# A change to a kernel

A Trainium2 kernel in raw Bass. Each change is traced through the code before it is run; then its result is given, and at the end why.

## The inputs

From the reference program:

~~~python
kernel_name = 'mk_xattn_seq_d1_seqx_r8_ac7d20'
_drawn_inputs = setup_inputs
def setup_inputs(seed: int=0):
    np.random.seed(seed)
    _w = jnp.asarray
    def _rec_inputs():
        import jax
        import jax.numpy as jnp
        _rk = jax.random.key(seed)
        x = -0.0002928 + 1 * jax.random.normal(jax.random.fold_in(_rk, 1), (16, 64, 256), jnp.float32)
        _lenS = 64 - jax.random.randint(jax.random.fold_in(_rk, 7), (16,), 0, max(1, 64 // 4) + 1, jnp.int32)
        _lenS2 = 64 - jax.random.randint(jax.random.fold_in(_rk, 8), (16,), 0, max(1, 64 // 4) + 1, jnp.int32)
        _ctx_2048P = jax.random.normal(jax.random.fold_in(_rk, 11), (16, 16, 256), jnp.float32)
        _ctx_2048c = jax.random.dirichlet(jax.random.fold_in(_rk, 511), 0.3 * jnp.ones((16,), jnp.float32), (16, 64))
        _ctx_2048t = jnp.einsum('bsk,bkd->bsd', _ctx_2048c, _ctx_2048P)
        _ctx_2048t = _ctx_2048t * jax.lax.rsqrt(jnp.mean(jnp.square(_ctx_2048t)) + 1e-12) * 0.953939
        ctx_2048 = -1.39393e-06 + 0.999914 * (_ctx_2048t + 0.3 * jax.random.normal(jax.random.fold_in(_rk, 611), (16, 64, 256), jnp.float32))
        return (x, ctx_2048)
    x, ctx_2048 = _rec_inputs()
    def _L0_xattn_setup():
        import jax, jax.numpy as jnp
        import numpy as np
        N, C, S, S2, H, CTX = (4, 64, 256, 256, 8, 64)
        EPS = 1e-05
        key = jax.random.key(seed)
        ks = jax.random.split(key, 6)
        sd = lambda fan: 1.0 / np.sqrt(fan)
        return {'input': jax.random.normal(ks[0], (N, C, S), jnp.float32), 'context': jax.random.normal(ks[1], (N, CTX, S2), jnp.float32), 'gamma': jnp.ones((C,), jnp.float32), 'beta': jnp.zeros((C,), jnp.float32), 'Wq': jax.random.normal(ks[2], (C * H, C), jnp.float32) * sd(C), 'bq': jnp.zeros((C * H,), jnp.float32), 'Wkv': jax.random.normal(ks[3], (C * H * 2, CTX), jnp.float32) * sd(CTX), 'bkv': jnp.zeros((C * H * 2,), jnp.float32), 'Wo': jax.random.normal(ks[4], (C, C * H), jnp.float32) * sd(C * H), 'bo': jnp.zeros((C,), jnp.float32)}
    _L0_xattn_all = _L0_xattn_setup()
    _L0_xattn_in = {k: v for k, v in _L0_xattn_all.items() if k in ('gamma', 'beta', 'Wq', 'bq', 'Wkv', 'bkv', 'Wo', 'bo')}
    del _L0_xattn_all
    return {'x': x, 'ctx_2048': ctx_2048, 'L0_xattn_gamma': _L0_xattn_in['gamma'], 'L0_xattn_beta': _L0_xattn_in['beta'], 'L0_xattn_Wq': _L0_xattn_in['Wq'], 'L0_xattn_bq': _L0_xattn_in['bq'], 'L0_xattn_Wkv': _L0_xattn_in['Wkv'], 'L0_xattn_bkv': _L0_xattn_in['bkv'], 'L0_xattn_Wo': _L0_xattn_in['Wo'], 'L0_xattn_bo': _L0_xattn_in['bo']}
def setup_inputs(seed=0):
    import zlib
    import numpy as np
    out = dict(_drawn_inputs(seed))
    spreads = {'L0_xattn_gamma': (1.0, 0.2),
     'L0_xattn_beta': (0.0, 0.1),
     'L0_xattn_bq': (0.0, 0.1),
     'L0_xattn_bkv': (0.0, 0.1),
     'L0_xattn_bo': (0.0, 0.1)}
    factors = {}
    for name, (base, spread) in spreads.items():
        noise = np.random.default_rng([zlib.crc32(name.encode()), seed]).standard_normal(out[name].shape)
        drawn = base * np.exp(spread * noise) if base else spread * noise
        out[name] = jnp.asarray(drawn.astype(out[name].dtype))
    for name, factor in factors.items():
        out[name] = (out[name] * factor).astype(out[name].dtype)
    return out
~~~

## The kernel

This version passes the check below. Parts that the changes do not touch are left out, as marked.

~~~python
import concourse.bass as bass
import concourse.mybir as mybir
from concourse.alu_op_type import AluOpType as ALU
from contextlib import ExitStack
N, C, S, H = 16, 64, 256, 8
P = 128
KT = S // P
PAIRS = H // 2
EPS = 1e-5
DIRECT = 2
LO_ON_VECTOR = tuple(range(N * H - 11, N * H, 2))
# ... lines 12 to 18 stand in the diff
W_BO = W_BV + H
W_GAMMA, W_BETA = W_BO + 1, W_BO + 2
W_COLS = W_BETA + 1
def xattn_program(nc, x_in, x_tiles_in, ctx_in, ctx_flat_in, wq_in, wk_in, w_in, out):
    fp32, fp32r, fp16 = mybir.dt.float32, mybir.dt.float32r, mybir.dt.float16
    ACT = mybir.ActivationFunctionType
    X = mybir.AxisListType.X
    stack = ExitStack()
    with stack:
        def sb(name, shape, dt):
            return stack.enter_context(nc.sbuf_tensor(name, shape, dt))
        def ps(name, shape):
            return stack.enter_context(nc.psum_tensor(name, shape, fp32))
        def sem(name):
            return stack.enter_context(nc.semaphore(name))
        x_raw = sb("x_raw", [C, N, S], fp32)
        ctx_raw = sb("ctx_raw", [P, N, S], fp32)
        w_sb = sb("w_sb", [P, W_COLS], fp32)
        xn = sb("xn", [C, N, S], fp32)
        x_all = sb("x_all", [P, N, S], fp32r)
        c_all = sb("c_all", [P, N, S], fp32r)
        a_hi = sb("a_hi", [P, H, 2 * C], fp32r)
        a_lo = sb("a_lo", [P, H, 2 * C], fp32r)
        b_w = sb("b_w", [P, 2, H * C], fp32r)
        bo2 = sb("bo2", [P, 1], fp32)
        x_res = sb("x_res", [P, N, P], fp32)
        x_seq = sb("x_seq", [P, 2, 2, S], fp32r)
# ... lines 46 to 49 left out
        t_a = sb("t_a", [P, 2, H, S], fp32r)
        t_b = sb("t_b", [P, 2, H, S], fp32r)
        neg_max = sb("neg_max", [P, 2, H, KT], fp32)
        neg_max_rows = sb("neg_max_rows", [H * KT, 2, P], fp32r)
        p_full = sb("p_full", [P, 2, KT * S], fp32)
        b_sb = p_full[:, 0, :]
        wk_sb = p_full[0:C, 1, :].rearrange("p (h c) -> p h c", h=H)
        p_hi = sb("p_hi", [P, 4, KT, S], fp16)
        wq_bq = p_hi[0:C].rearrange("p b t s -> p (b t s)").bitcast(fp32).rearrange("p (h c) -> p h c", h=H)
        p_lo = sb("p_lo", [P, 4, KT, S], fp16)
        inv_sum = sb("inv_sum", [P, 2, 4], fp32)
        z_n = sb("z_n", [P, 2, KT, H * C], fp32)
        ctx_spread = z_n[:].rearrange("p q t k -> p (q t k)")
# ... lines 63 to 72 left out
        var = sb("var", [P, N], fp32)
        root = sb("root", [P, N], fp32)
# ... lines 75 to 81 stand in the diff
        top = sb("top", [1, 2], fp32)
        warm = sb("warm", [1, 1], fp32)
        u_bound = sb("u_bound", [1, 1], fp32)
        u_unscale = sb("u_unscale", [P, 1], fp32)
        u_scale = sb("u_scale", [P, 1], fp32)
        ps_max = ps("ps_max", [P, 2, KT * S])
        ps_sc = ps("ps_sc", [P, 2, KT * S])
        ps_z = ps("ps_z", [P, 2, 512])
        ps_t = ps("ps_t", [P, 2 * S])
# ... lines 91 to 106 stand in the diff
        dma_cmax = [sem(f"dma_cmax{b}") for b in range(2)]
        dma_cseq = [sem(f"dma_cseq{b}") for b in range(2)]
        dma_negmax = [sem(f"dma_negmax{b}") for b in range(2)]
        dma_out = [sem(f"dma_out{b}") for b in range(2)]
        pe_t, pe_s1, pe_s2, pe_av = sem("pe_t"), sem("pe_s1"), sem("pe_s2"), sem("pe_av")
        pe_u, pe_mt, pe_y = sem("pe_u"), sem("pe_mt"), sem("pe_y")
        act_thi, act_phi, act_p = sem("act_thi"), sem("act_phi"), sem("act_p")
        dve_tlo, dve_max, dve_inv, dve_zn = sem("dve_tlo"), sem("dve_max"), sem("dve_inv"), sem("dve_zn")
        dve_ulo, dve_y = sem("dve_ulo"), sem("dve_y")
        act_uhi, act_mt = sem("act_uhi"), sem("act_mt")
        pool_plo, pool_z4, dve_z2, pool_z1 = sem("pool_plo"), sem("pool_z4"), sem("dve_z2"), sem("pool_z1")
        block = stack.enter_context(nc.Block())
        def need(eng, s, count):
            if not (isinstance(count, int) and count <= 0):
                eng.wait_ge(s, count)
        def at(n, h, shift):
            dn, head = divmod(h + shift, H)
            seq = n + dn
            if isinstance(seq, int) and not 0 <= seq < N:
                return None
            return seq, dn, head
        def peeled_step(n, h, at_n, at_h):
# ... lines 129 to 138 stand in the diff
            i = m * H + head
            by_vector = sum(j <= i for j in LO_ON_VECTOR) if isinstance(i, int) else 0
            if isinstance(i, int) and i in LO_ON_VECTOR:
                eng.wait_ge(dve_plo, by_vector)
            else:
                need(eng, pool_plo, i + 1 - by_vector)
        def t_banks(turn):
# ... lines 146 to 189 stand in the diff
            def step(n, half, par, h):
                if h == 3 and (e := at(n, 0, -2 * H)):
                    m, dn, _ = e
                    need(sp, dve_y, m + 1)
                    sp.dma_start(out[:, bass.ds(m, 1), :], x_res[:, bass.ds(m, 1), :]).then_inc(dma_out[par], 16)
                if h == 1 and (e := at(n, 0, H)):
# ... lines 196 to 203 stand in the diff
                    m, dn, _ = e
# ... lines 205 to 214 stand in the diff
                if h == 6 and (e := at(n, 0, H)):
                    m, dn, _ = e
                    q = (par + dn) % 2
# ... lines 218 to 224 stand in the diff
        def _(pe):
            mm = nc.tensor.matmul
            def products_a(bank):
                for h in range(bank * H // 2, (bank + 1) * H // 2):
                    col = h % (H // 2) * 2 * C
                    last = mm(ps_max[:, bank, col:col + 2 * C].rearrange("p (d c) -> p d c", d=2), wq_bq[:, h, :],
                              wk_sb[:, h:h + 1, :].broadcast_to([C, 2, C]), start=True, stop=True)
                last.then_inc(pe_a, 1)
# ... lines 233 to 236 left out
            pe.wait_ge(dve_stats, N)
            for a in range(2):
                last = mm(ps_m[:, a * N:(a + 1) * N], mean_w[:], stats[:, :, 1 + 3 * a], start=True, stop=True)
# ... lines 240 to 259 stand in the diff
                    m, dn, first = e
                    q, bank = (par + dn) % 2, first // 2 % 2
                    if first == 0:
                        need(pe, dve_ulo, 2 * (m + 1))
                    need(pe, dve_zn, m * PAIRS + first // 2 - 1)
                    if isinstance(m, int):
                        lo_done(pe, m, first)
                    lo_done(pe, m, first + 1)
                    for head in (first, first + 1):
                        buf = head % 4
                        for qt in range(KT):
                            qs = slice(qt * P, (qt + 1) * P)
                            z0 = (qt * 2 + head % 2) * Z_W
                            for kt in range(KT):
# ... lines 274 to 276 left out
                                last = mm(ps_z[:, bank, z0:z0 + Z_W], p_lo[:, buf, kt, qs], u_h, start=False, stop=(kt == KT - 1))
                        last.then_inc(pe_av, 1)
                if h % 2 == 0 and (e := at(n, h, T_AHEAD)):
# ... lines 280 to 294 left out
                    for k in range(2):
                        mm(bank[:, k * S:(k + 1) * S], a_hi[:, head + k, :], x_seq[:, q, 0, :], start=True, stop=False)
                        last = mm(bank[:, k * S:(k + 1) * S], a_lo[:, head + k, :], x_seq[:, q, 1, :], start=False, stop=True)
                    last.then_inc(pe_t, 1)
                if e := at(n, h, 0):
# ... lines 300 to 310 left out
                    for kt in range(KT):
                        keys = slice(kt * P, (kt + 1) * P)
                        mm(ps_sc[:, bank, kt * S:(kt + 1) * S], c_seq[:, par, 0, keys], t_a[:, par, head, :], start=True, stop=False)
                        last = mm(ps_sc[:, bank, kt * S:(kt + 1) * S], c_seq[0:C + 1, par, 1, keys], t_b[0:C + 1, par, head, :],
                                  start=False, stop=True)
                    last.then_inc(pe_s2, 1)
                if e := at(n, h, MAX_AHEAD):
                    m, dn, head = e
# ... lines 319 to 325 stand in the diff
                            need(pe, dma_cmax[q], 16 * (fills(half, par, dn) - 1))
                    if head % 2 == 0:
                        need(pe, act_thi, m * PAIRS + head // 2 + 1)
                    need(pe, dve_max, m * H + head - 1)
                    for qt in range(KT):
                        last = mm(ps_max[:, bank, qt * S:(qt + 1) * S], t_a[:, q, head, qt * P:(qt + 1) * P], c_m,
                                  start=True, stop=True)
                    last.then_inc(pe_s1, 1)
                if h == 1 and (e := at(n, 0, -2 * H)):
                    m, dn, _ = e
# ... lines 336 to 339 left out
                    if at(n, 0, 0):
                        need(pe, dve_ulo, 2 * (n + 1))
                    nc.tensor.transpose(ps_m[:, 0:P], z_1[:].rearrange("p t c -> p (t c)"), ident[:]).then_inc(pe_y, 1)
                if e := u_step(n, h):
# ... lines 344 to 383 stand in the diff
                def hi(to, rows):
                    nc.scalar.activation(to[:, bank * H // 2:(bank + 1) * H // 2, :].rearrange("p h c -> p (h c)"), ps_max[rows, bank, :],
                                         ACT.Copy, scale=C ** -0.5).then_inc(act_ahi, 1)
                act.wait_ge(pe_a, bank + 1)
# ... lines 388 to 417 stand in the diff
                    need(act, pe_t, m * PAIRS + head // 2 + 1)
                    need(act, pe_s2, (m - 2) * H + head + 2)
                    nc.scalar.activation(t_a[:, (par + dn) % 2, head:head + 2, :].rearrange("p h s -> p (h s)"),
                                         t_bank(m * PAIRS + head // 2), ACT.Copy).then_inc(act_thi, 1)
                if e := at(n, h, 0):
                    m, dn, head = e
                    buf = head % 4
                    scores = ps_sc[:, head % 2, :]
                    need(act, pe_s2, m * H + head + 1)
                    need(act, pe_av, m * H + head - 3)
                    nc.scalar.activation(p_hi[:, buf, :, :].rearrange("p t s -> p (t s)"), scores, ACT.Exp).then_inc(act_phi, 1)
                    lo_done(act, m, head - 2)
                    nc.scalar.activation(p_full[:, head % 2, :], scores, ACT.Exp).then_inc(act_p, 1)
                if e := u_step(n, h):
                    m, dn, kt = e
                    q = (par + dn) % 2
                    need(act, pe_u, 2 * m + kt + 1)
                    need(act, pe_av, (m - 1) * H)
                    if isinstance(m, int):
                        need(act, pool_u1, 1)
                    nc.scalar.activation(u_hi[:, q, kt, :, 0:C], ps_m[:].rearrange("p (h c) -> p h c", h=H), ACT.Copy).then_inc(act_uhi, 1)
                if h == 5 and (e := at(n, 0, H)):
                    m, dn, _ = e
                    q = (par + dn) % 2
# ... lines 442 to 450 stand in the diff
            nc.gpsimd.memset(mean_w[:], 1.0 / (2 * P)).then_inc(pool_const, 1)
            nc.gpsimd.memset(ones_row[:], 1.0).then_inc(pool_const, 1)
# ... lines 453 to 456 left out
            nc.gpsimd.memset(a_lo[C:P].bitcast(fp32), 0.0).then_inc(pool_a0, 1)
# ... lines 458 to 492 stand in the diff
                    need(pool, act_p, m * H + head + 1)
                    need(pool, pe_av, m * H + head - 3)
                    nc.gpsimd.tensor_tensor(p_lo[:, buf, :, :].rearrange("p t s -> p (t s)"), p_full[:, head % 2, :],
                                            p_hi[:, buf, :, :].rearrange("p t s -> p (t s)"), ALU.subtract).then_inc(pool_plo, 1)
                if h == 3 and (e := at(n, 0, -H)) and not last_sequence(e[0]):
                    m, dn, _ = e
                    z = z_n[:, (par + dn) % 2, :, :]
                    need(pool, dve_zn, (m + 1) * PAIRS)
                    need(pool, dve_z2, m)
                    nc.gpsimd.tensor_tensor(z_4[:], z[:, :, 0:4 * C], z[:, :, 4 * C:8 * C], ALU.add).then_inc(pool_z4, 1)
                if h == 6 and (e := at(n, 0, -H)) and not last_sequence(e[0]):
                    m, dn, _ = e
# ... lines 505 to 511 stand in the diff
            def chain(instruction):
# ... lines 513 to 528 stand in the diff
                    heads = slice(bank * H // 2, (bank + 1) * H // 2)
                    nc.vector.scalar_tensor_tensor(out=a_lo[to, heads, :].rearrange("p h c -> p (h c)"), in0=ps_max[to, bank, :],
                                                   scalar=C ** -0.5, in1=hi[:, heads, :].bitcast(fp32).rearrange("p h c -> p (h c)"),
                                                   op0=ALU.mult, op1=ALU.subtract).then_inc(dve_alo, 1)
            nc.vector.memset(x_seq[C:P, :, 1, :].bitcast(fp32), 1.0).then_inc(dve_ones, 1)
            nc.vector.memset(c_seq[C:P, :, 1, :].bitcast(fp32), 1.0).then_inc(dve_ones, 1)
            nc.vector.memset(b_w[C:P, 1, :].bitcast(fp32), 0.0).then_inc(dve_ones, 1)
            for n in range(N):
                if n % CHUNK == 0:
                    dve.wait_ge(dma_xt[n // CHUNK], 16)
                nc.vector.bn_stats(stats[:, n, :], x_res[:, n, :]).then_inc(dve_stats, 1)
            a_low(0)
            dve.wait_ge(pe_mean, 1)
            chain(nc.vector.tensor_reduce(mu[:], ps_m[:, 0:2 * N].rearrange("p (a n) -> p n a", a=2), X, ALU.add))
            mu2 = mu[:].rearrange("p (n a) -> p n a", a=1).broadcast_to([P, N, 2])
            parts = stats[:].rearrange("p n (a k) -> p n a k", a=2)
            chain(nc.vector.tensor_tensor(dev[:], parts[:, :, :, 1], mu2, ALU.subtract))
# ... lines 546 to 552 stand in the diff
            dve.wait_ge(act_root, 1)
# ... lines 554 to 587 stand in the diff
                    need(dve, act_thi, m * PAIRS + head // 2 + 1)
                    nc.vector.tensor_tensor(t_b[0:C, q, head:head + 2, :].rearrange("p h s -> p (h s)"),
                                            t_bank(m * PAIRS + head // 2)[0:C, :],
                                            t_a[0:C, q, head:head + 2, :].bitcast(fp32).rearrange("p h s -> p (h s)"),
                                            ALU.subtract).then_inc(dve_tlo, 1)
                z_step = at(n, h, -AV_BEHIND) if h % 2 == 0 else None
# ... lines 594 to 610 left out
                if h == 5 and (e := at(n, 0, -H)):
                    m, dn, _ = e
# ... lines 613 to 618 left out
                    nc.vector.tensor_tensor(z_2[:], z_4[:, :, 0:2 * C], z_4[:, :, 2 * C:4 * C], ALU.add).then_inc(dve_z2, 1)
                    if last_sequence(m):
                        need(dve, dve_z2, m + 1)
                        need(dve, pe_y, m)
                        nc.vector.tensor_tensor(z_1[:], z_2[:, :, 0:C], z_2[:, :, C:2 * C], ALU.add).then_inc(dve_z1, 1)
                if h == 1 and (e := at(n, 0, -2 * H)):
# ... lines 625 to 632 stand in the diff
                if e := u_step(n, h):
                    m, dn, kt = e
                    q = (par + dn) % 2
                    need(dve, act_uhi, 2 * m + kt + 1)
                    nc.vector.tensor_tensor(u_lo[:, q, kt, :, :], ps_m[:].rearrange("p (h c) -> p h c", h=H), u_hi[:, q, kt, :, 0:C],
                                            ALU.subtract).then_inc(dve_ulo, 1)
                if isinstance(n, int) and n * H + h in LO_ON_VECTOR:
                    dve.wait_ge(act_p, n * H + h + 1)
# ... lines 641 to 649 stand in the diff
    import concourse.bacc as bacc
    from concourse.bass_utils import run_bass_kernel_spmd
    def heads(w):
# ... lines 653 to 678 left out
~~~

## The check

Each version is built for the chip and then run in the instruction-level simulator with its race detector on. The run must end, and the outputs must be finite and agree with the reference within bounds. A version can fail by a data race, a semaphore race, a deadlock, NaN or inf, wrong values, a read of memory that it has not written, or a refusal by the build. The simulator fills memory that was never written with NaN and refuses most reads of bytes that still belong to an earlier tile.

## Change 1, to the kernel above

~~~diff
--- before.py
+++ after.py
@@ -12,7 +12,8 @@
 T_EARLY = 6
 T_AHEAD, MAX_AHEAD, AV_BEHIND = 14, 12, 3
 CHUNK = 4
-PIECES = ((0, 1), (1, 2)) + tuple((n, n + 2) for n in range(2, N, 2))
+C_PIECES = ((0, 2), (2, 4), (4, 8), (8, 12), (12, 16))
+X_LOADS = ((0, 2), (2, 4), (4, 16))
 U_TOP = 16384.0
 U_W = C + 2
 W_V, W_O, W_BV = 0, H * C, 2 * H * C
@@ -75,7 +76,6 @@
         y0 = sb("y0", [P, N], fp32)
         y1 = sb("y1", [P, N], fp32)
         y2 = sb("y2", [P, N], fp32)
-        rstd = sb("rstd", [P, N], fp32)
         xn_scale = sb("xn_scale", [P, N], fp32)
         xn_shift = sb("xn_shift", [P, N], fp32)
         tops = sb("tops", [P, 2], fp32)
@@ -91,16 +91,17 @@
         ps_m = ps("ps_m", [P, 512])
         Z_W = C + 1
         dma_xt = [sem(f"dma_xt{c}") for c in range(N // CHUNK)]
-        dma_x = [sem(f"dma_x{g}") for g in range(2)]
-        dma_qk, dma_w, dma_flat = sem("dma_qk"), sem("dma_w"), sem("dma_flat")
-        dma_c = [sem(f"dma_c{c}") for c in range(N // CHUNK)]
+        dma_x = [sem(f"dma_x{g}") for g in range(len(X_LOADS))]
+        dma_qk, dma_w, dma_w_tail, dma_flat = sem("dma_qk"), sem("dma_w"), sem("dma_w_tail"), sem("dma_flat")
+        dma_c = [sem(f"dma_c{c}") for c in range(len(C_PIECES))]
         pool_const, pool_a0, pool_u1 = sem("pool_const"), sem("pool_a0"), sem("pool_u1")
         dve_plo, dve_z1 = sem("dve_plo"), sem("dve_z1")
         pool_xn, dve_ones = sem("pool_xn"), sem("dve_ones")
-        pool_c_hi, pool_c_lo, pool_xb = sem("pool_c_hi"), sem("pool_c_lo"), sem("pool_xb")
+        act_chi, dve_clo, pool_clo, pool_xb = sem("act_chi"), sem("dve_clo"), sem("pool_clo"), sem("pool_xb")
+        dve_tops = sem("dve_tops")
         dve_step = sem("dve_step")
-        dve_stats, dve_q, dve_var, dve_xn, dve_xlo = sem("dve_stats"), sem("dve_q"), sem("dve_var"), sem("dve_xn"), sem("dve_xlo")
-        dve_tops, dve_bound, dve_scale, dve_bo, dve_uscale, pool_b, dve_alo = sem("dve_tops"), sem("dve_bound"), sem("dve_scale"), sem("dve_bo"), sem("dve_uscale"), sem("pool_b"), sem("dve_alo")
+        dve_stats, dve_q, dve_var, dve_xlo = sem("dve_stats"), sem("dve_q"), sem("dve_var"), sem("dve_xlo")
+        dve_bound, dve_scale, dve_bo, dve_uscale, act_bhi, dve_blo, dve_alo = sem("dve_bound"), sem("dve_scale"), sem("dve_bo"), sem("dve_uscale"), sem("act_bhi"), sem("dve_blo"), sem("dve_alo")
         act_table, act_root, act_ahi, act_xhi, act_b = sem("act_table"), sem("act_root"), sem("act_ahi"), sem("act_xhi"), sem("act_b")
         pe_mean, pe_var, pe_a, pe_bw, pe_tops, pe_bound = sem("pe_mean"), sem("pe_var"), sem("pe_a"), sem("pe_bw"), sem("pe_tops"), sem("pe_bound")
         dma_xseq = [sem(f"dma_xseq{b}") for b in range(2)]
@@ -129,10 +130,12 @@
             return isinstance(n, int) and (n, h) == (at_n, at_h)
         def direct(m):
             return isinstance(m, int) and m < DIRECT
-        def chunks_by(n, m):
-            return N // CHUNK if n == FIRST - 1 else m // CHUNK + 1
-        def pieces_by(n, m):
-            return len(PIECES) if n == FIRST - 1 else next(p for p, (_, end) in enumerate(PIECES) if m < end) + 1
+        def c_ready(eng, m):
+            piece = next(p for p, (_, end) in enumerate(C_PIECES) if m < end)
+            if piece:
+                eng.wait_ge(pool_clo, piece)
+            else:
+                eng.wait_ge(dve_clo, 1)
         def last_sequence(m):
             return isinstance(m, int) and m == N - 1
         def lo_done(eng, m, head):
@@ -146,44 +149,48 @@
             return 3 if isinstance(turn, int) and turn < T_EARLY else 1
         def t_bank(turn):
             return (ps_t[:], ps_z[:, 0], ps_z[:, 1])[turn % 3 if t_banks(turn) == 3 else 0]
-        X_HIGH_AT = {(-2, 7): 2, (-1, 1): 3, (-1, 3): 4, (-1, 6): 5, (-1, 7): 6, (0, 1): 7, (0, 3): 8}
-        X_LOW_AT = {(-1, 2): 2, (-1, 7): 3, (0, 1): 4, (0, 3): 5, (0, 5): 6, (1, 1): 7, (1, 3): 8}
-        FIRST, LAST = 2, 11
-        def run(eng, step):
-            for n in range(-3, FIRST):
-                for h in range(H):
-                    step(n, n // 2, n % 2, h)
-            with eng.Fori(FIRST // 2, (LAST + 1) // 2) as pair:
-                for par in range(2):
-                    for h in range(H):
-                        step(pair * 2 + par, pair, par, h)
-            for n in range(LAST + 1, N + 2):
+        X_HIGH_AT = {(-2, 3): 2, (-2, 5): 3, (-1, 2): 4, (-1, 4): 5} | {(m - 5, 2): m for m in range(6, N)}
+        X_LOW_AT = {(-1, 1): 2, (-1, 3): 3} | {(m - 4, 3): m for m in range(4, N)}
+        XN_AT = {(m - 5, 4): m for m in range(6, N)}
+        C_HIGH_AT = {(-2, 4): 1, (-1, 1): 2, (-1, 3): 3, (0, 3): 4}
+        XB_AT = {(c * CHUNK + 1, 6): c for c in range(N // CHUNK)}
+        C_LOW_AT = {(2, 0): 4}
+        def run(step):
+            for n in range(-3, N + 2):
                 for h in range(H):
                     step(n, n // 2, n % 2, h)
         def u_step(n, h):
-            if isinstance(n, int) and (n, h) in ((-1, 7), (0, 1)):
-                return 0, -n, n + 1
-            if h in (3, 7) and not (isinstance(n, int) and n < 0) and (e := at(n, 0, H)):
+            if n == 0:
+                return {2: (0, 0, 0), 3: (0, 0, 1), 6: (1, 1, 0), 7: (1, 1, 1)}.get(h)
+            if h in (3, 7) and n > 0 and (e := at(n, 0, H)):
                 return e[0], 1, h // 4
             return None
         def fills(half, par, dn):
             return half + (par + dn) // 2 + 1
         def chunk(c):
             return slice(c * CHUNK, (c + 1) * CHUNK)
+        def load_x(eng, g):
+            first, end = X_LOADS[g]
+            eng.dma_start(x_raw[:, first:end, :], x_in[:, first:end, :]).then_inc(dma_x[g], 16)
         def load_ctx(eng, c):
+            first, end = C_PIECES[c]
             for part in range(2):
-                eng.dma_start(ctx_raw[part * C:(part + 1) * C, chunk(c)], ctx_in[:, chunk(c), :]).then_inc(dma_c[c], 16)
+                eng.dma_start(ctx_raw[part * C:(part + 1) * C, first:end], ctx_in[:, first:end, :]).then_inc(dma_c[c], 16)
         @block.sync
         def _(sp):
+            sp.dma_start(wk_sb, wk_in).then_inc(dma_qk, 16)
             for c in range(N // CHUNK):
                 sp.dma_start(x_res[:, chunk(c), :], x_tiles_in[:, chunk(c), :]).then_inc(dma_xt[c], 16)
-            sp.dma_start(x_raw[:, chunk(0), :], x_in[:, chunk(0), :]).then_inc(dma_x[0], 16)
+            load_x(sp, 0)
             load_ctx(sp, 0)
+            load_x(sp, 1)
+            sp.dma_start(w_sb[0:C, 0:W_BO], w_in[:, 0:W_BO]).then_inc(dma_w, 16)
+            load_ctx(sp, 1)
             sp.dma_start(ctx_spread, ctx_flat_in).then_inc(dma_flat, 16)
-            load_ctx(sp, 1)
-            sp.dma_start(x_raw[:, CHUNK:N, :], x_in[:, CHUNK:N, :]).then_inc(dma_x[1], 16)
-            for c in range(2, N // CHUNK):
-                load_ctx(sp, c)
+            load_ctx(sp, 2)
+            load_x(sp, 2)
+            load_ctx(sp, 3)
+            load_ctx(sp, 4)
             x_from, x_to, c_from = x_all[:].bitcast(fp32), x_seq[:].bitcast(fp32), c_all[:].bitcast(fp32)
             c_to, c_max_to, rows_from = c_seq[:].bitcast(fp32), c_max[:].bitcast(fp32), neg_max_rows[:].bitcast(fp32)
             t_b_to = t_b[:].bitcast(fp32)
@@ -196,8 +203,7 @@
                     m, dn, _ = e
                     q = (par + dn) % 2
                     need(sp, pe_s2, (n - 1) * H + H)
-                    if isinstance(n, int):
-                        need(sp, pool_c_lo, chunks_by(n, m))
+                    c_ready(sp, m)
                     for slot, rows in ((0, P), (1, C)):
                         sp.dma_start(c_to[0:rows, q, slot:slot + 1, :], c_from[0:rows, bass.ds(m, 1), :]).then_inc(dma_cseq[q], 16)
                 if h == 5 and (e := at(n, 0, 3 * H)) and not direct(e[0]):
@@ -205,10 +211,9 @@
                     q = (par + dn) % 2
                     need(sp, pe_t, (n + 1) * PAIRS + PAIRS)
                     need(sp, pe_s1, (n + 1) * H + H)
-                    if isinstance(n, int):
-                        need(sp, act_xhi, pieces_by(n, m))
-                        need(sp, dve_xlo, pieces_by(n, m))
-                        need(sp, pool_c_lo, chunks_by(n, m))
+                    need(sp, act_xhi, m + 1)
+                    need(sp, dve_xlo, m + 1)
+                    c_ready(sp, m)
                     for slot, rows in ((0, P), (1, C)):
                         sp.dma_start(x_to[0:rows, q, slot:slot + 1, :], x_from[0:rows, bass.ds(m, 1), :]).then_inc(dma_xseq[q], 16)
                     sp.dma_start(c_max_to[:, q:q + 1, :], c_from[:, bass.ds(m, 1), :]).then_inc(dma_cmax[q], 16)
@@ -218,7 +223,7 @@
                     need(sp, act_mt, m + 1)
                     sp.dma_start(t_b_to[C:C + 1, q, :, :].rearrange("o h (t s) -> o (h t) s", t=KT),
                                  rows_from[:, q, :]).then_inc(dma_negmax[q], 16)
-            run(sp, step)
+            run(step)
             for b in range(2):
                 sp.wait_ge(dma_out[b], 16 * (N // 2))
         @block.tensor
@@ -240,20 +245,27 @@
             last.then_inc(pe_mean, 1)
             pe.wait_ge(dve_q, 1)
             mm(ps_m[:, 64:64 + 2 * N], mean_w[:], dev2[:].rearrange("p n a -> p (n a)"), start=True, stop=True).then_inc(pe_var, 1)
-            pe.wait_ge(dma_w, 16 * 2)
-            for h in range(H):
-                wo_h = w_sb[0:C, W_O + h * C:W_O + (h + 1) * C]
-                for half in range(2):
-                    rows = slice(half * C, (half + 1) * C)
-                    mm(ps_sc[rows, 0, h * C:(h + 1) * C], w_sb[0:C, W_V + h * C:W_V + (h + 1) * C], wo_h, start=True, stop=True)
-                    last = mm(ps_sc[rows, 1, 0:1], wo_h, w_sb[0:C, W_BV + h:W_BV + h + 1], start=(h == 0), stop=(h == H - 1))
-            last.then_inc(pe_bw, 1)
+            def products_b(heads):
+                for h in heads:
+                    wv_h, wo_h = (w_sb[0:C, w + h * C:w + (h + 1) * C] for w in (W_V, W_O))
+                    for half in range(2):
+                        rows = slice(half * C, (half + 1) * C)
+                        mm(ps_sc[rows, 0, h * C:(h + 1) * C], wv_h, wo_h, start=True, stop=True)
+                        last = mm(ps_sc[rows, 1, 0:1], wo_h, w_sb[0:C, W_BV + h:W_BV + h + 1], start=(h == 0), stop=(h == H - 1))
+                last.then_inc(pe_bw, 1)
             def step(n, half, par, h):
-                if peeled_step(n, h, -2, 7):
+                if peeled_step(n, h, -2, 4):
+                    pe.wait_ge(dma_w, 16)
+                    pe.wait_ge(dma_w_tail, 32)
+                    products_b(range(0, H // 2))
+                if peeled_step(n, h, -2, 5):
+                    products_b(range(H // 2, H))
+                if peeled_step(n, h, -1, 6):
                     pe.wait_ge(dve_tops, 2)
+                    pe.wait_ge(act_mt, 1)
                     nc.tensor.transpose(ps_m[0:1, 0:P], tops[:, 0:1], ident[:])
                     nc.tensor.transpose(ps_m[0:1, P:2 * P], tops[:, 1:2], ident[:]).then_inc(pe_tops, 1)
-                if peeled_step(n, h, -1, 2):
+                if peeled_step(n, h, -1, 7):
                     pe.wait_ge(dve_bound, 1)
                     mm(ps_m[:, S:S + 1], ones_row[:], u_bound[:], start=True, stop=True).then_inc(pe_bound, 1)
                 if h % 2 == 0 and (e := at(n, h, -AV_BEHIND - 1)):
@@ -319,7 +331,7 @@
                     q, bank = (par + dn) % 2, head % 2
                     if direct(m):
                         c_m = c_all[:, m, :]
-                        need(pe, pool_c_lo, 1)
+                        c_ready(pe, m)
                     else:
                         c_m = c_max[:, q, :]
                         if head == 0:
@@ -344,40 +356,38 @@
                     m, dn, kt = e
                     q = (par + dn) % 2
                     keys = slice(kt * P, (kt + 1) * P)
-                    if isinstance(m, int) and m == 0:
+                    if kt == 0:
+                        need(pe, dma_cseq[q], 32 * fills(half, par, dn))
+                    if m == 0:
                         if kt == 0:
-                            need(pe, dma_cseq[q], 32)
-                            need(pe, pool_b, 3)
-                            need(pe, dve_ones, 3)
-                            need(pe, act_mt, 1)
+                            pe.wait_ge(act_bhi, 1)
+                            pe.wait_ge(dve_blo, 1)
+                            pe.wait_ge(dve_ones, 3)
                         else:
-                            need(pe, dve_ulo, 1)
+                            pe.wait_ge(dve_ulo, 1)
+                    elif m == 1:
+                        if kt == 0:
+                            pe.wait_ge(act_mt, 2)
+                        else:
+                            pe.wait_ge(dve_ulo, 3)
                     elif kt == 0:
-                        need(pe, dma_cseq[q], 32 * fills(half, par, dn))
-                        if isinstance(n, int) and n < 2:
-                            need(pe, dve_ulo, 2 * m)
-                        else:
-                            need(pe, dve_y, n - 1)
+                        pe.wait_ge(dve_y, m - 1)
                     else:
-                        need(pe, act_mt, n + 2)
+                        pe.wait_ge(act_mt, m + 1)
                     mm(ps_m[:], c_seq[:, q, 0, keys], b_w[:, 0, :], start=True, stop=False)
                     mm(ps_m[:], c_seq[:, q, 1, keys], b_w[:, 1, :], start=False, stop=True).then_inc(pe_u, 1)
                 if h == 5 and (e := at(n, 0, H)):
                     m, dn, _ = e
                     need(pe, dve_max, (m + 1) * H)
-                    if isinstance(m, int) and m == 0:
-                        need(pe, dve_uscale, 1)
-                    else:
-                        need(pe, dve_ulo, 2 * m + 1)
+                    need(pe, dve_ulo, 2 * m if m < 2 else 2 * m + 1)
                     nc.tensor.transpose(ps_m[0:H * KT, 0:P], neg_max[:, (par + dn) % 2, :, :].rearrange("p h t -> p (h t)"),
                                         ident[:]).then_inc(pe_mt, 1)
-            run(pe, step)
+            run(step)
         @block.scalar
         def _(act):
             act.dma_start(wq_bq, wq_in).then_inc(dma_qk, 16)
-            act.dma_start(wk_sb, wk_in).then_inc(dma_qk, 16)
-            act.dma_start(w_sb[0:C, :], w_in).then_inc(dma_w, 16)
-            act.dma_start(w_sb[C:P, W_BO:W_COLS], w_in[:, W_BO:W_COLS]).then_inc(dma_w, 16)
+            for part in range(2):
+                act.dma_start(w_sb[part * C:(part + 1) * C, W_BO:W_COLS], w_in[:, W_BO:W_COLS]).then_inc(dma_w_tail, 16)
             act.wait_ge(pool_const, 3)
             nc.scalar.activation(warm[:], ones_row[:, 0:1], ACT.Sqrt).then_inc(act_table, 1)
             def a_high(bank):
@@ -388,30 +398,26 @@
                 hi(a_hi[0:C], slice(0, C))
                 hi(a_lo[C:C + 1], slice(C, C + 1))
                 hi(a_hi[C:P], slice(0, C))
-            def x_high(p):
-                first, end = PIECES[p]
-                piece = xn[:, first:end, :]
-                if first < DIRECT:
-                    act.wait_ge(dve_xn, end)
-                else:
-                    act.wait_ge(pool_xn, end - DIRECT)
-                if first < DIRECT:
-                    for slot in range(2):
-                        last = nc.scalar.activation(x_seq[0:C, first:end, slot, :], piece, ACT.Copy)
-                else:
-                    last = nc.scalar.activation(x_all[0:C, first:end, :], piece, ACT.Copy)
+            def x_high(m):
+                act.wait_ge(dma_x[next(g for g, (_, end) in enumerate(X_LOADS) if m < end)], 16)
+                for to in (x_seq[0:C, m, 0, :], x_seq[0:C, m, 1, :]) if m < DIRECT else (x_all[0:C, m, :],):
+                    last = nc.scalar.activation(to, x_raw[:, m, :], ACT.Identity, bias=xn_shift[0:C, m:m + 1], scale=xn_scale[0:C, m:m + 1])
                 last.then_inc(act_xhi, 1)
+            def c_high(c):
+                first, end = C_PIECES[c]
+                act.wait_ge(dma_c[c], 32)
+                nc.scalar.activation(c_all[:, first:end, :], ctx_raw[:, first:end, :], ACT.Copy).then_inc(act_chi, 1)
             act.wait_ge(pool_a0, 1)
             a_high(0)
             a_high(1)
+            c_high(0)
             act.wait_ge(dve_var, 1)
             nc.scalar.activation(root[:], var[:], ACT.Sqrt).then_inc(act_root, 1)
             act.wait_ge(act_table, 1)
             nc.scalar.activation(warm[:], ones_row[:, 0:1], ACT.Exp).then_inc(act_table, 1)
+            act.wait_ge(dve_scale, 1)
             x_high(0)
             x_high(1)
-            act.wait_ge(pe_bw, 1)
-            nc.scalar.activation(b_sb, ps_sc[:, 0, :], ACT.Copy).then_inc(act_b, 1)
             def step(n, half, par, h):
                 if h % 2 == 0 and (e := at(n, h, T_AHEAD)):
                     m, dn, head = e
@@ -442,9 +448,17 @@
                     need(act, pe_mt, m + 1)
                     need(act, dma_negmax[q], 16 * (fills(half, par, dn) - 1))
                     nc.scalar.activation(neg_max_rows[:, q, :], ps_m[0:H * KT, 0:P], ACT.Copy).then_inc(act_mt, 1)
-                if (p := X_HIGH_AT.get((n, h)) if isinstance(n, int) else None):
-                    x_high(p)
-            run(act, step)
+                if (m := X_HIGH_AT.get((n, h))):
+                    x_high(m)
+                if (c := C_HIGH_AT.get((n, h))):
+                    c_high(c)
+                if peeled_step(n, h, -2, 7):
+                    act.wait_ge(pe_bw, 2)
+                    nc.scalar.activation(b_sb, ps_sc[:, 0, :], ACT.Copy).then_inc(act_b, 1)
+                if peeled_step(n, h, 0, 0):
+                    act.wait_ge(dve_uscale, 1)
+                    nc.scalar.activation(b_w[:, 0, :], b_sb, ACT.Copy, scale=u_scale[:]).then_inc(act_bhi, 1)
+            run(step)
         @block.gpsimd
         def _(pool):
             nc.gpsimd.memset(ident[:], 0.0).then_inc(pool_const, 1)
@@ -458,35 +472,31 @@
             pool.wait_ge(pool_a0, 1)
             nc.gpsimd.memset(u_hi[:, :, :, :, C:U_W], 1.0).then_inc(pool_u1, 1)
             pool.wait_ge(pool_u1, 1)
-            def split_ctx(c):
-                pool.wait_ge(dma_c[c], 32)
-                nc.gpsimd.tensor_scalar(c_all[:, chunk(c), :], ctx_raw[:, chunk(c), :], 1.0, 1.0, ALU.mult, ALU.mult).then_inc(pool_c_hi, 1)
-                pool.wait_ge(pool_c_hi, c + 1)
-                nc.gpsimd.tensor_tensor(c_all[C:P, chunk(c), :], ctx_raw[C:P, chunk(c), :], c_all[C:P, chunk(c), :].bitcast(fp32),
-                                        ALU.subtract).then_inc(pool_c_lo, 1)
-                pool.wait_ge(pool_c_lo, c + 1)
-            split_ctx(0)
-            split_ctx(1)
-            for c, seqs in ((0, range(DIRECT, CHUNK)), (1, range(CHUNK, N))):
-                pool.wait_ge(dma_x[c], 16)
-                pool.wait_ge(dve_scale, 1)
-                for n in seqs:
-                    nc.gpsimd.tensor_scalar(xn[:, n, :], x_raw[:, n, :], xn_scale[0:C, n:n + 1], xn_shift[0:C, n:n + 1],
-                                            ALU.mult, ALU.add).then_inc(pool_xn, 1)
-            pool.wait_ge(pool_xn, N - DIRECT)
-            split_ctx(2)
-            pool.wait_ge(dve_uscale, 1)
-            nc.gpsimd.tensor_scalar(b_sb, b_sb, 1.0, u_scale[:], ALU.mult, ALU.mult).then_inc(pool_b, 1)
-            pool.wait_ge(pool_b, 1)
-            nc.gpsimd.tensor_scalar(b_w[:, 0, :], b_sb, 1.0, 1.0, ALU.mult, ALU.mult).then_inc(pool_b, 1)
-            pool.wait_ge(pool_b, 2)
-            nc.gpsimd.tensor_tensor(b_w[0:C, 1, :], b_sb[0:C], b_w[0:C, 0, :].bitcast(fp32), ALU.subtract).then_inc(pool_b, 1)
-            pool.wait_ge(pool_b, 3)
-            split_ctx(3)
+            def normalise(m):
+                pool.wait_ge(dma_x[next(g for g, (_, end) in enumerate(X_LOADS) if m < end)], 16)
+                nc.gpsimd.tensor_scalar(xn[:, m, :], x_raw[:, m, :], xn_scale[0:C, m:m + 1], xn_shift[0:C, m:m + 1],
+                                        ALU.mult, ALU.add).then_inc(pool_xn, 1)
+            def c_low(c):
+                first, end = C_PIECES[c]
+                pool.wait_ge(act_chi, c + 1)
+                nc.gpsimd.tensor_tensor(c_all[C:P, first:end, :], ctx_raw[C:P, first:end, :], c_all[C:P, first:end, :].bitcast(fp32),
+                                        ALU.subtract).then_inc(pool_clo, 1)
+            pool.wait_ge(dve_scale, 1)
+            for m in range(4):
+                normalise(m)
+            c_low(1)
+            c_low(2)
+            normalise(4)
+            normalise(5)
+            c_low(3)
             def step(n, half, par, h):
-                if peeled_step(n, h, 1, 6):
+                if (m := XN_AT.get((n, h))):
+                    normalise(m)
+                if (c := C_LOW_AT.get((n, h))):
+                    c_low(c)
+                if (c := XB_AT.get((n, h))) is not None:
                     pool.wait_ge(dve_bo, 1)
-                    nc.gpsimd.tensor_scalar(x_res[:], x_res[:], 1.0, bo2[:], ALU.mult, ALU.add).then_inc(pool_xb, 1)
+                    nc.gpsimd.tensor_scalar(x_res[:, chunk(c), :], x_res[:, chunk(c), :], 1.0, bo2[:], ALU.mult, ALU.add).then_inc(pool_xb, 1)
                 if (e := at(n, h, 0)) and not (isinstance(e[0], int) and e[0] * H + e[2] in LO_ON_VECTOR):
                     m, dn, head = e
                     buf = head % 4
@@ -505,7 +515,7 @@
                     need(pool, dve_z2, m + 1)
                     need(pool, pe_y, m)
                     nc.gpsimd.tensor_tensor(z_1[:], z_2[:, :, 0:C], z_2[:, :, C:2 * C], ALU.add).then_inc(pool_z1, 1)
-            run(pool, step)
+            run(step)
         @block.vector
         def _(dve):
             steps = [0]
@@ -513,16 +523,11 @@
                 steps[0] += 1
                 instruction.then_inc(dve_step, 1)
                 dve.wait_ge(dve_step, steps[0])
-            def normalise(p):
-                first, end = PIECES[p]
-                for n in range(first, end):
-                    nc.vector.tensor_scalar(xn[:, n, :], x_raw[:, n, :], xn_scale[0:C, n:n + 1], xn_shift[0:C, n:n + 1],
-                                            ALU.mult, ALU.add).then_inc(dve_xn, 1)
-            def x_low(p):
-                first, end = PIECES[p]
-                dve.wait_ge(act_xhi, p + 1)
-                to = x_seq[:, first:end, 0, :] if first < DIRECT else x_all[:, first:end, :]
-                nc.vector.tensor_tensor(to[C:P], xn[:, first:end, :], to[0:C].bitcast(fp32), ALU.subtract).then_inc(dve_xlo, 1)
+            def x_low(m):
+                dve.wait_ge(act_xhi, m + 1)
+                dve.wait_ge(pool_xn, m + 1)
+                to = x_seq[:, m, 0, :] if m < DIRECT else x_all[:, m, :]
+                nc.vector.tensor_tensor(to[C:P], xn[:, m, :], to[0:C].bitcast(fp32), ALU.subtract).then_inc(dve_xlo, 1)
             def a_low(bank):
                 dve.wait_ge(act_ahi, 3 * (bank + 1))
                 for to, hi in ((slice(0, C), a_hi[0:C]), (slice(C + 32, C + 33), a_lo[C:C + 1])):
@@ -546,7 +551,10 @@
             chain(nc.vector.tensor_tensor(dev2[:], dev[:], dev[:], ALU.mult))
             nc.vector.scalar_tensor_tensor(out=dev2[:], in0=parts[:, :, :, 2], scalar=2.0 / P, in1=dev2[:], op0=ALU.mult,
                                            op1=ALU.add).then_inc(dve_q, 1)
-            a_low(1)
+            dve.wait_ge(act_chi, 1)
+            first, end = C_PIECES[0]
+            nc.vector.tensor_tensor(c_all[C:P, first:end, :], ctx_raw[C:P, first:end, :], c_all[C:P, first:end, :].bitcast(fp32),
+                                    ALU.subtract).then_inc(dve_clo, 1)
             dve.wait_ge(pe_var, 1)
             chain(nc.vector.tensor_reduce(var[:], ps_m[:, 64:64 + 2 * N].rearrange("p (n a) -> p n a", a=2), X, ALU.add))
             nc.vector.tensor_scalar_add(var[:], var[:], EPS).then_inc(dve_var, 1)
@@ -554,34 +562,33 @@
             chain(nc.vector.reciprocal(y0[:], root[:]))
             chain(nc.vector.tensor_tensor(y1[:], y0[:], y0[:], ALU.mult))
             chain(nc.vector.tensor_tensor(y1[:], y1[:], var[:], ALU.mult))
-            chain(nc.vector.tensor_scalar(y2[:], y1[:], -0.5, 1.5, ALU.mult, ALU.add))
-            chain(nc.vector.tensor_tensor(rstd[:], y0[:], y2[:], ALU.mult))
-            dve.wait_ge(dma_w, 16 * 2)
-            chain(nc.vector.tensor_scalar(xn_scale[0:C], rstd[0:C], w_sb[0:C, W_GAMMA:W_GAMMA + 1], None, ALU.mult))
+            chain(nc.vector.scalar_tensor_tensor(out=y2[:], in0=y1[:], scalar=-3.0, in1=y0[:], op0=ALU.add, op1=ALU.mult))
+            dve.wait_ge(dma_w_tail, 32)
+            chain(nc.vector.tensor_scalar(xn_scale[0:C], y2[0:C], w_sb[0:C, W_GAMMA:W_GAMMA + 1], -0.5, ALU.mult, ALU.mult))
             chain(nc.vector.tensor_tensor(xn_shift[0:C], mu[0:C], xn_scale[0:C], ALU.mult))
             nc.vector.tensor_scalar(xn_shift[0:C], xn_shift[0:C], -1.0, w_sb[0:C, W_BETA:W_BETA + 1], ALU.mult, ALU.add).then_inc(dve_scale, 1)
-            dve.wait_ge(dve_scale, 1)
-            dve.wait_ge(dma_x[0], 16)
-            normalise(0)
-            normalise(1)
             x_low(0)
+            a_low(1)
             x_low(1)
-            dve.wait_ge(dma_flat, 16)
-            nc.vector.tensor_reduce(tops[:, 0:1], ctx_spread, X, ALU.max, apply_absolute_value=True).then_inc(dve_tops, 1)
-            dve.wait_ge(pe_bw, 1)
-            nc.vector.tensor_tensor(bo2[:], ps_sc[:, 1, 0:1], w_sb[:, W_BO:W_BO + 1], ALU.add).then_inc(dve_bo, 1)
             def step(n, half, par, h):
-                if peeled_step(n, h, -2, 5):
+                if peeled_step(n, h, -1, 4):
+                    dve.wait_ge(dma_flat, 16)
+                    nc.vector.tensor_reduce(tops[:, 0:1], ctx_spread, X, ALU.max, apply_absolute_value=True).then_inc(dve_tops, 1)
                     dve.wait_ge(act_b, 1)
                     nc.vector.tensor_reduce(tops[:, 1:2], b_sb, X, ALU.max, apply_absolute_value=True).then_inc(dve_tops, 1)
-                if peeled_step(n, h, -1, 0):
+                    nc.vector.tensor_tensor(bo2[:], ps_sc[:, 1, 0:1], w_sb[:, W_BO:W_BO + 1], ALU.add).then_inc(dve_bo, 1)
+                if peeled_step(n, h, -1, 6):
                     dve.wait_ge(pe_tops, 1)
                     chain(nc.vector.tensor_reduce(top[:], ps_m[0:1, 0:2 * P].rearrange("p (a q) -> p a q", a=2), X, ALU.max))
                     nc.vector.tensor_tensor(u_bound[:], top[:, 0:1], top[:, 1:2], ALU.mult).then_inc(dve_bound, 1)
-                if peeled_step(n, h, -1, 3):
+                if peeled_step(n, h, -1, 7):
                     dve.wait_ge(pe_bound, 1)
                     chain(nc.vector.tensor_scalar(u_unscale[:], ps_m[:, S:S + 1], C / U_TOP, 1e-30, ALU.mult, ALU.max))
                     nc.vector.reciprocal(u_scale[:], u_unscale[:]).then_inc(dve_uscale, 1)
+                if peeled_step(n, h, 0, 1):
+                    dve.wait_ge(act_bhi, 1)
+                    nc.vector.scalar_tensor_tensor(out=b_w[0:C, 1, :], in0=b_sb[0:C], scalar=u_scale[0:C], in1=b_w[0:C, 0, :].bitcast(fp32),
+                                                   op0=ALU.mult, op1=ALU.subtract).then_inc(dve_blo, 1)
                 if h % 2 == 0 and (e := at(n, h, T_AHEAD)):
                     m, dn, head = e
                     q = (par + dn) % 2
@@ -625,8 +632,7 @@
                     m, dn, _ = e
                     q = (par + dn) % 2
                     need(dve, pe_y, m + 1)
-                    if isinstance(m, int):
-                        need(dve, pool_xb, 1)
+                    need(dve, pool_xb, m // CHUNK + 1)
                     nc.vector.scalar_tensor_tensor(out=x_res[:, bass.ds(m, 1), :], in0=ps_m[:, 0:P].rearrange("p (o s) -> p o s", o=1),
                                                    scalar=u_unscale[:], in1=x_res[:, bass.ds(m, 1), :], op0=ALU.mult,
                                                    op1=ALU.add).then_inc(dve_y, 1)
@@ -641,9 +647,9 @@
                     dve.wait_ge(pe_av, n * H + h - 3)
                     nc.vector.tensor_tensor(p_lo[:, h % 4, :, :].rearrange("p t s -> p (t s)"), p_full[:, h % 2, :],
                                             p_hi[:, h % 4, :, :].rearrange("p t s -> p (t s)"), ALU.subtract).then_inc(dve_plo, 1)
-                if (p := X_LOW_AT.get((n, h)) if isinstance(n, int) else None):
-                    x_low(p)
-            run(dve, step)
+                if (m := X_LOW_AT.get((n, h))):
+                    x_low(m)
+            run(step)
 def kernel(x, ctx_2048, L0_xattn_gamma, L0_xattn_beta, L0_xattn_Wq, L0_xattn_bq, L0_xattn_Wkv, L0_xattn_bkv, L0_xattn_Wo,
            L0_xattn_bo):
     import numpy as np
~~~

### Trace

1. The hunks, in order.
 - Constants: `C_PIECES` and `X_LOADS` replace `PIECES`.
 - Buffers: `rstd` goes.
 - Semaphores: `dma_w_tail`, `act_chi`, `dve_clo`, `pool_clo`, `act_bhi` and `dve_blo` arrive; the `pool_b` and `pool_c_*` semaphores leave.
 - Helpers: `c_ready`, the step tables, and a fully unrolled `run`; `u_step` moves to (0,2), (0,3), (0,6), (0,7) and then h 3 and 7.
 - SP: loads reordered, waits per sequence.
 - PE: `products_b` split over (-2,4) and (-2,5) into `ps_sc`; the tops transposes move to (-1,6), the bound to (-1,7); u and neg_max waits on `ps_m` are new.
 - ACT: `x_high` reads `x_raw` directly; `c_high`; `b_sb` written at (-2,7); `b_w[:, 0, :]` written at (0,0).
 - Pool: `normalise`, `c_low`, residual bias by chunk.
 - DVE: `a_low(1)` after `x_low(0)`; tops at (-1,4); scale at (-1,7); `b_w[0:C, 1, :]` at (0,1); `rstd` folded into `xn_scale`.

2. Weights. Are all columns loaded under the waits used? `w_sb[0:C, 0:W_BO]` covers W_V, W_O and the biases W_BV, on `dma_w` 16. Both halves of W_BO to W_COLS come on `dma_w_tail`, 2 × 16 = 32. PE waits for both; DVE waits for 32 before gamma. Every column has a writer and a wait.

3. Rsqrt algebra. `y2 = (y1 - 3) * y0`, then `xn_scale = y2 * gamma * -0.5` gives y0(1.5 - 0.5·y1)·gamma, the old value. The shift is -mu·scale + beta, unchanged.

4. Context split. Piece 0 is (0,2): ACT copies it (`act_chi` 1), DVE subtracts (`dve_clo` 1). Pool does pieces 1, 2, 3 and 4 in order, so `pool_clo` equals the piece index. `c_ready(m=0)` takes the DVE branch; m=5 is piece 2 and waits for 2; m=15 is piece 4 and waits for 4. The counts match.

5. X split. `act_xhi` runs m=0, 1, then 2 at (-2,3), 3 at (-2,5), 4 and 5 at (-1,2) and (-1,4), then 6 at (1,2), up to 15 at (10,2). The increments come in m order, and `act_xhi, m + 1` fits. `pool_xn` also rises in m order: 0 to 5, then `XN_AT`. `x_low` waits for both.

6. Deadlock around (-1,4) to (0,1)? DVE at (-1,4) needs `act_b` 1, which ACT gives at (-2,7) after `pe_bw` 2, given at PE (-2,5). PE (-1,5) transposes `neg_max` of m=0 after `dve_max` 8; head 7's maximum product sits at (-1,3). ACT then gives `act_mt` 1, PE (-1,6) gives `pe_tops`, DVE gives `dve_bound`, PE (-1,7) gives `pe_bound`, DVE gives `dve_uscale`, and ACT (0,0) takes it. No cycle appears.

7. `ps_sc` reuse. Does DVE's `bo2` read of bank 1 finish before PE's scores overwrite it? PE (-1,7) waits for `dve_bound`, which DVE issues later than `bo2` with a `chain` wait between. Head 1's scores come at (0,1). That read is ahead of the write.

8. `b_sb`'s lifetime. `b_sb = p_full[:, 0, :]` is unchanged, so it shares bytes with the probability buffer of even heads. The removed Pool block consumed `b_sb` before its steps began, and PE waited `need(pe, pool_b, 3)` at the old (-1,7) u step, before the first scores at (0,0). That wait is gone. What keeps p_full slot 0 intact until the new readers?

9. ACT at step (0,0), in code order. `at(0, 0, 0)` gives m=0, head=0. It waits for `pe_s2` 1, writes p_hi, then executes `nc.scalar.activation(p_full[:, head % 2, :], scores, ACT.Exp)` with head % 2 = 0: all 512 columns of slot 0. Further down the same step, `peeled_step(n, h, 0, 0)` waits for `dve_uscale` and executes `activation(b_w[:, 0, :], b_sb, ACT.Copy, scale=u_scale[:])`. The Exp has already replaced the weight product. The new reader comes after the overwrite in program order on one queue, on every schedule.

10. Is that read at least ordered with the write? The Exp increments `act_p`, but no `act_p` wait stands before the `b_w` instruction. `u_step(0,0)` returns nothing, and no table entry adds an ACT instruction at (0,0). `dve_uscale` derives from PE (-1,7) and earlier work, not from this Exp. So the same-engine write and read of slot 0 are back to back without a semaphore. The Trainium skill's Vector page measured stale data in such a pair, for a ScalarE accumulator output used as the next op's scale operand too; this kernel's DVE `chain` waits after each dependent step. The pair is unordered.

11. The second reader. DVE at (0,1) waits for `act_bhi` 1 and reads `b_sb[0:C]` for `b_w[0:C, 1, :]`. ACT at (0,2) writes slot 0 again for head 2, after `pe_s2` 3 and `lo_done(act, 0, 0)`, which is `pool_plo` 1. Does either follow `dve_blo`? PE's only printed wait on `dve_blo` is in `u_step(0,2)`, placed after the head-2 scores in the same PE step. Pool's subtraction for head 0 needs only ACT work. The printed waits do not hold ACT's head-2 Exp behind DVE's read: a cross-engine write-after-read race as well. The waits of PE lines 300 to 310 are left out.

12. Values even without a detector. `b_w` would be the exponentials of head 0's scores times u_scale, not Wv·Wo. Then u, z and the output are finite but wrong.

13. `a_low(1)` reads `ps_max` bank 1 after `x_low(0)`. PE writes that bank for head 1 at (-2,5), with `need(pe, dve_max, 0)` skipped and `act_thi` 1 and `dve_clo` 1 behind it in the printed lines of that block. Neither follows `a_low(1)`. Whether a `dve_alo` wait orders it stands in left-out lines 280 to 294, so this remains open.

14. Tail: residual bias chunk c runs at (4c+1, 6). DVE at (m+2, 1) waits for m // 4 + 1: m=0 reads at (2,1) after chunk 0 from (1,6), and m=15 reads at (17,1) after chunk 3 from (13,6). This closes.

15. Weighing. The overwrite of `b_sb` by head 0's Exp is certain and would give wrong values. Its accesses are also unordered: ACT write then ACT read of p_full slot 0 without a wait, and DVE's read against ACT's head-2 write. The race detector would meet these during the run, before outputs are compared. The forecast is a data race, with wrong values as the alternative if the detector finds the accesses ordered.

Verdict before the run: it fails with a data race (chance of passing: 4 in 100).

### Result

The version failed with a data race.

~~~text
PsumBankConflict: PSUM bank conflict (core 0): PE WRITE(ps_max) and the earlier DVE READ(ps_max) both use PSUM bank 1, partitions 0-31, and nothing orders them: the earlier instruction is DVE instruction #37 and engine PE is only synchronized with DVE instructions through #36.
Prior Instruction I-5502 : DVE TensorScalarPtr wait:S[act_ahi]>=6 out=[dt.float32r@a_lo_set+512:[[1024, 64], [1, 512]]] in=[dt.float32@ps_max_set+512:[[1024, 64], [1, 512]], 0.125, dt.float32@a_hi_set+512:[[1024, 64], [1, 512]]] op0=AluOpType.mult reverse0=False op1=AluOpType.subtract reverse1=False apply_transpose=False is_tensor_scalar_addr=False is_scalar_tensor_tensor=True is_tensor_tensor_scan=False negate_second_output=False  update:S[dve_alo]++1
Current Instruction I-381 :  PE Matmult wait:S[dve_clo]>=1 out=[dt.float32@ps_max_set+512:[[1024, 128], [1, 256]]] in=[dt.float32r@c_all_set:[[4096, 128], [1, 256]], dt.float32r@t_a_set+256:[[4096, 128], [1, 128]]] start_tensor_calc=True stop_tensor_calc=True tile_size=(128, 128) tile_position=(0, 0) 
~~~

## Why change 1 failed

Another version passed the same check. Against the failing version (the hunks that bear on the fault; 2 others are left out):

~~~diff
--- before.py
+++ after.py
@@ -53,7 +53,7 @@
         neg_max = sb("neg_max", [P, 2, H, KT], fp32)
         neg_max_rows = sb("neg_max_rows", [H * KT, 2, P], fp32r)
         p_full = sb("p_full", [P, 2, KT * S], fp32)
-        b_sb = p_full[:, 0, :]
+        b_sb = sb("b_sb", [P, H * C], fp32)[:]
         wk_sb = p_full[0:C, 1, :].rearrange("p (h c) -> p h c", h=H)
         p_hi = sb("p_hi", [P, 4, KT, S], fp16)
         wq_bq = p_hi[0:C].rearrange("p b t s -> p (b t s)").bitcast(fp32).rearrange("p (h c) -> p h c", h=H)
@@ -339,6 +339,9 @@
                     if head % 2 == 0:
                         need(pe, act_thi, m * PAIRS + head // 2 + 1)
                     need(pe, dve_max, m * H + head - 1)
+                    if m == 0 and head < 2:
+                        pe.wait_ge(dve_alo, 2 * (head + 1))
+                        pe.wait_ge(act_ahi, 3 * (head + 1))
                     for qt in range(KT):
                         last = mm(ps_max[:, bank, qt * S:(qt + 1) * S], t_a[:, q, head, qt * P:(qt + 1) * P], c_m,
                                   start=True, stop=True)
@@ -371,7 +374,10 @@
                         else:
                             pe.wait_ge(dve_ulo, 3)
                     elif kt == 0:
-                        pe.wait_ge(dve_y, m - 1)
+                        if m == 2:
+                            pe.wait_ge(dve_ulo, 4)
+                        else:
+                            pe.wait_ge(dve_y, m - 2)
                     else:
                         pe.wait_ge(act_mt, m + 1)
                     mm(ps_m[:], c_seq[:, q, 0, keys], b_w[:, 0, :], start=True, stop=False)
~~~

The deciding rule is the Trainium skill's PSUM page: two engines must not touch one bank and quadrant at the same time, and the hardware neither stalls nor arbitrates.

The change moves `a_low(1)` from ahead of the variance steps to after `x_low(0)`. Counted from the printed Vector instructions, `x_low(0)` is #36 and the first half of `a_low(1)` is #37, which reads `ps_max[to, bank, :]` in bank 1. The message's `a_lo_set+512` is head 4, bank 1's first head.

PE writes that bank for head 1 of sequence 0 at step (-2,5). There `need(pe, dve_max, m * H + head - 1)` has count 0 and is skipped, and `c_ready` gives only `dve_clo` 1. PE is ordered through #36, likely by a `dve_xlo` wait in left-out lines.

In the passing kernel, `a_low(1)` stood ahead of `x_low(0)`, so the same ordering covered it.

The repair adds `pe.wait_ge(dve_alo, 2 * (head + 1))`: 4 for head 1, the total after both banks' two instructions. The `act_ahi` wait orders ACT's reads likewise. This is a cure.

On a chip nothing orders the two accesses either. An overlap raises `PSUM_COLLISION`, and an early PE write would corrupt `a_lo`. How often is not run.

The trace in hindsight. The forecast was right, but by a wrong cause: steps 8 to 12 and 15 blame `b_sb`.

Step 13 named the reported pair exactly, then left it open on left-out lines. The result settles that nothing there orders it.

Step 15 is false: "The race detector would meet these". It met `ps_max` bank 1 at (-2,5), before ACT's head-0 Exp at (0,0). The `b_sb` overwrite follows from the code, not run; the passing version gives it its own buffer.

The steps never tested `pe.wait_ge(dve_y, m - 1)`. At (1,3), m=2 needs `dve_y` 1, whose `pe_y` PE issues only at (2,1): a deadlock by the code, not run. The passing version changes that wait. PE would stop there before any output is written, so step 12's wrong output and step 15's alternative of wrong values would not be reached.

To carry over. When a PSUM read is moved later on its engine, find the next write of that bank and recount whether its waits still cover the read's new position. For the first trips, check which count-0 waits are skipped.
